# A change to a kernel

A Trainium2 kernel in raw Bass. Each change is traced through the code before it is run; then its result is given, and at the end why.

## The inputs

From the reference program:

~~~python
kernel_name = 'mk_xattn_ffn_d1_seqx_r4_f78b94'
~~~

The reference program's inputs, by name, type and shape:

~~~text
x: float32 [4, 512, 256]
ctx_1024: float32 [4, 1024, 256]
mask_BxS2_ik0: int32 [4, 1024]
L0_xattn_w_q: float32 [256, 256]
L0_xattn_w_k: float32 [256, 256]
L0_xattn_w_v: float32 [256, 256]
L0_xattn_w_o: float32 [256, 256]
L0_ffn_ln1_weight: float32 [256]
L0_ffn_ln1_bias: float32 [256]
L0_ffn_ln2_weight: float32 [256]
L0_ffn_ln2_bias: float32 [256]
L0_ffn_qkv_weight: float32 [384, 256]
L0_ffn_proj_weight: float32 [256, 256]
L0_ffn_router_weight: float32 [8, 256]
L0_ffn_moe_w1: float32 [8, 256, 512]
L0_ffn_moe_w2: float32 [8, 512, 256]
~~~

## The kernel

This version passes the check below. Parts that the changes do not touch are left out, as marked.

~~~python
import numpy as np
import collections
import concourse.bass as bass
from concourse import mybir
from contextlib import ExitStack
F32 = mybir.dt.float32
F32R = mybir.dt.float32r
BF16 = mybir.dt.bfloat16
I32 = mybir.dt.int32
U32 = mybir.dt.uint32
ALU = mybir.AluOpType
ACT = mybir.ActivationFunctionType
AX = mybir.AxisListType
P = 128
B, SQ, SK, D = 4, 512, 1024, 256
H, DK = 16, 16
KC = D // P
QT, KT = SQ // P, SK // P
NT = B * QT
# ... lines 20 to 32 left out
def attention_order():
    def maxes(quad):
        return [("max", quad, hp, qt, kh) for hp in range(2) for qt in range(QT) for kh in range(2)] + [("nm", quad), ("mxt", quad)]
    before = [("rate", 0), ("xn", 0), ("w", "q"), ("c", 0, 1), ("w", "k"), ("xT", 0), ("k", 0, 1, 0), ("k", 0, 1, 1), ("rope", 0, 1), ("c", 0, 0),
# ... lines 37 to 58 left out
    def place(time):
# ... lines 60 to 62 left out
        first, last = when(max(8 * (quad - 1) - LEAD, 0)), when(8 * quad - LEAD)
# ... lines 64 to 78 left out
    after = [("moments", 0), ("out", QUADS - 1), ("oT", B - 1), ("oP", B - 1, 0), ("oP", B - 1, 1)]
    order = before + [j for now in steps for what, j in now if what in ("job", "finish")] + after
    index = {j: n for n, j in enumerate(order)}
    assert len(index) == len(timed) + len(before) + len(after)
    for b in range(1, B):
        assert index[("xT", b)] < index[("out", 4 * (b - 1))]
        assert b < 2 or index[("oT", b - 2)] < index[("xn", b)] and index[("oP", b - 2, 1)] < index[("xT", b)]
# ... lines 86 to 92 stand in the diff
    def sem(name):
        return ctx.enter_context(nc.semaphore(name))
# ... lines 95 to 99 left out
    keep = [sb(f"keep{i}", [P, 512]) for i in range(2)]
    stats = sb("stats", [P, NT, 6])
# ... lines 102 to 104 left out
    rstd = sb("rstd", [P, NT])
# ... lines 106 to 125 left out
    ones = outT[0:2, :]
# ... lines 127 to 132 left out
    x_in = [sem(f"x_in{b}") for b in range(B)]
    w_in = {w: sem(f"w{w}_in") for w in "qkvo"}
    ident_in, mask_in = sem("ident_in"), sem("mask_in")
    tab_in = [sem(f"tab_in{i}") for i in range(2)]
    c_in, first_in, quad_in = sem("c_in"), sem("first_in"), sem("quad_in")
    ones_set, ones_in, mask_set = sem("ones_set"), sem("ones_in"), sem("mask_set")
    shut_out = [sem(f"shut_out{b}") for b in range(B)]
    keep_in = [sem(f"keep_in{i}") for i in range(2)]
    stack_in = [sem(f"stack_in{i}") for i in range(3)]
# ... lines 142 to 148 stand in the diff
    score_ready, exp_done, pv_done, outT_set = sem("score_ready"), sem("exp_done"), sem("pv_done"), sem("outT_set")
# ... lines 150 to 173 left out
    for now in group_steps:
# ... lines 175 to 178 left out
    def by_pe(j):
        return pe_done, pe_no[j]
    def by_act(j):
        return act_done, act_no[j]
# ... lines 183 to 195 left out
        return by_act(j) if in_ring(j) and not (j[0] in ("q", "k") and turned_by_dve(j)) else by_dve(j)
# ... lines 197 to 213 left out
    def kept(j):
# ... lines 215 to 354 left out
    def _(pool):
        steps = [0]
        def step(ins):
            steps[0] += 1
            ins.then_inc(pool_step, 1)
        def settle():
            pool.wait_ge(pool_step, steps[0])
# ... lines 362 to 371 left out
        for j in order:
# ... lines 373 to 384 left out
            else:
                b, part = j[1:]
# ... lines 387 to 397 left out
        def fetch(n):
            src, chunks, cols, _ = pieces[n]
# ... lines 400 to 420 left out
    def _(act):
        def load_weight(w):
            act.dma_start(wraw[w], io["w" + w].rearrange("(k p) n -> p k n", p=P)).then_inc(w_in[w], 16)
        load_weight("q")
        load_weight("k")
# ... lines 426 to 431 stand in the diff
                tiles = slice(0, QT) if j[1] == 0 else slice(QT, NT)
# ... lines 433 to 436 left out
            if kind == "w":
                act.wait_ge(w_in[j[1]], 16)
                nc.scalar.activation(w_hi[j[1]][:, :, :], wraw[j[1]], ACT.Copy).then_inc(act_done, 1)
                return
            act.wait_ge(*by_pe(j))
            slot = slot_of(j)
            if kind in ("xT", "oT"):
# ... lines 444 to 446 left out
                dst, src = xT_hi[:, :, :], slot[:, :, :]
            elif kind in ("q", "k"):
                b, part, eo = (j[1], 2, j[2]) if kind == "q" else j[1:]
# ... lines 450 to 452 left out
                dst, src = turn_a[set_of(b, part)][:, eo, :], slot
            elif kind == "v":
# ... lines 455 to 460 left out
                dst, src = vaug[b % 2][:, kt:kt + 2, :, 0:DK], slot.rearrange("p (k h d) -> p k h d", k=2, h=H)
            else:
# ... lines 463 to 465 left out
                dst, src = mxp[:, :], slot[0:8, :]
            nc.scalar.activation(dst, src, ACT.Copy).then_inc(act_done, 1)
        def exponential(n):
# ... lines 469 to 471 left out
            nc.scalar.activation(probs[:, n % NP, :], narrow[ring_no["score", n] % 3][:, :], ACT.Exp, scale=DK ** -0.5).then_inc(exp_done, 1)
        def take_out(quad):
            act.wait_ge(pv_done, 8 * (quad + 1))
            if quad >= 1:
                act.wait_ge(*by_pe(("out", quad - 1)))
            nc.scalar.activation(outT[:, :], values[:, :], ACT.Copy).then_inc(outT_set, 1)
        for j in before:
            job(j)
        act.wait_ge(ones_in, 12 * 16)
# ... lines 481 to 487 stand in the diff
                elif what == "weigh" and j % 8 == 7:
                    take_out(j // 8)
                elif what in ("job", "finish"):
                    job(j)
# ... lines 492 to 497 stand in the diff
        def step(ins):
            steps[0] += 1
            ins.then_inc(dve_step, 1)
        def settle():
            dve.wait_ge(dve_step, steps[0])
# ... lines 503 to 520 left out
        for j in order:
# ... lines 522 to 565 left out
            elif kind == "rope":
                b, part = j[1:]
# ... lines 568 to 617 left out
    def _(pe):
        pe.wait_ge(ident_in, 16)
        def product(out, left, right, part=None):
# ... lines 621 to 713 left out
        def score(n):
# ... lines 715 to 721 left out
            nc.tensor.matmul(narrow[ring_no["score", n] % 3][:, :], kst[u % 3][r:r + R_ALL, h, P * kt:P * kt + P],
                             qst[u % 3][r:r + R_ALL, h, :], start=True, stop=True).then_inc(score_ready, 1)
# ... lines 724 to 739 left out
        for now in group_steps:
# ... lines 741 to 754 left out
E_, F, EH = 8, 512, 4
FC = F // P
REP = H // EH
QKV = D + 2 * EH * DK
LEAST = -3.4028234663852886e38
# ... lines 760 to 770 stand in the diff
        needs[item] = [i for i in after if i[1] >= 0]
    for j in range(QT):
        add(("first", j), ("rates", 0), ("T", j - 1, KC - 1))
        add(("keep", j), ("rates", 0), ("res", j - 2), ("n2", j - 2), ("qkvout", j, B - 1))
        for k in range(KC):
            add(("T", j, k), ("first", j), ("Thi", j, 0) if k else ("Thi", j - 1, KC - 1))
            add(("Thi", j, k), ("T", j, k), ("qkv", j - 1, B - 1), ("Tlo", j - 1, k))
# ... lines 778 to 784 stand in the diff
            add(("qkvout", j, s), ("qkv", j, s), ("mix", j - 2, B - 1), ("v0", j - 2))
# ... lines 786 to 795 left out
        add(("shares", j), ("exps", j))
        add(("res", j), ("hadd", j, 1), ("hadd", j, 0))
# ... lines 798 to 810 stand in the diff
        ready = [i for i in needs if i not in ended and all(n in ended for n in needs[i])]
        def begin(i):
            return max([free[work[i[0]][0]]] + [ended[n] + 0.25 for n in needs[i]])
        item = min(ready, key=lambda i: (begin(i), i[1]))
        engine, cost = work[item[0]]
        free[engine] = ended[item] = begin(item) + cost
        order.append((begin_of(ended, item, cost), item))
# ... lines 818 to 824 stand in the diff
    def sb(name, shape, dt=F32):
        return ctx.enter_context(nc.sbuf_tensor(name, shape, dt))
# ... lines 827 to 837 stand in the diff
    stats = sb("stats2", [P, B, 6])
# ... lines 839 to 868 stand in the diff
    proj_bank = narrow[2]
    router_bank, rank_bank, total_bank = values[:, 0:B * E_], values[:, B * E_:2 * B * E_], values[:, 2 * B * E_:2 * B * E_ + E_]
    xv = xt[:, :, :].rearrange("p (s t) d -> p s t d", s=B)
# ... lines 872 to 884 stand in the diff
            if item[0] in kinds:
# ... lines 886 to 889 left out
    def by_pe(*item):
        return pe_done, pe_no[item]
    def by_act(*item):
        return act_done, act_no[item]
    def by_dve(*item):
        return dve_done, dve_no[item]
    def shared(j, s, a):
# ... lines 897 to 902 stand in the diff
    @block.sync
    def _(sp):
        def load_expert(e):
            for i, (hi, lo) in enumerate((w1, w2)):
                for n, dst in enumerate((hi, lo)):
                    sp.dma_start(dst[:, e, :, :].rearrange("p k n -> p (k n)").bitcast(F32), split_dram[("w1", "w2")[i]][e][n]).then_inc(expert_in, 16)
        sp.dma_start(lncol[:, :, :], io["lncol"]).then_inc(first_in, 16)
# ... lines 910 to 936 stand in the diff
    @block.gpsimd
    def _(pool):
        sum_rows = out.rearrange("(s t p) d -> t p s d", s=B, p=P)
        for item in order:
            if item[0] == "res":
                j = item[1]
                pool.wait_ge(*by_dve("hadd", j, 0))
                pool.wait_ge(*by_dve("hadd", j, 1))
                pool.wait_ge(x_out, 16 * QT)
                pool.dma_start(sum_rows[j], hs[j % 2][:, :, :], accum_op=ALU.add).then_inc(sum_out[j], 16)
# ... lines 947 to 957 stand in the diff
            kind = item[0]
            if kind == "root":
                j, r = item[1:]
                act.wait_ge(*by_dve(("moments", "again", "stats")[r], j))
                if r < 2:
                    nc.scalar.activation(std1[:, :, :], var1[:, :, :], ACT.Sqrt).then_inc(act_done, 1)
                else:
                    nc.scalar.activation(std[:, :], varc[:, :], ACT.Sqrt).then_inc(act_done, 1)
            elif kind == "first":
                j = item[1]
                act.wait_ge(*by_dve("rates", 0))
                if j > 0:
                    act.wait_ge(*by_pe("T", j - 1, KC - 1))
# ... lines 971 to 999 left out
            elif kind == "Ahi":
                j, c = item[1:]
                act.wait_ge(*by_pe("ao", j, B - 1))
                if j > 0:
                    act.wait_ge(*by_pe("proj", j - 1, B - 1))
                nc.scalar.activation(aT_hi[:, c, :], ao_banks[c], ACT.Copy).then_inc(act_done, 1)
            elif kind == "keep":
                j = item[1]
                if j > 1:
                    act.wait_ge(*by_act("n2", j - 2))
# ... lines 1010 to 1012 left out
                last.then_inc(act_done, 1)
# ... lines 1014 to 1031 stand in the diff
    @block.vector
    def _(dve):
        steps = [0]
        def step(ins):
            steps[0] += 1
            ins.then_inc(dve_step, 1)
        def settle():
            dve.wait_ge(dve_step, steps[0])
# ... lines 1040 to 1048 left out
        for item in order:
# ... lines 1050 to 1084 left out
            elif kind == "score":
                j, s = item[1:]
                part = prod[:, SLOT[s]:SLOT[s] + s + 1, :]
# ... lines 1088 to 1130 left out
            elif kind == "rn":
                j = item[1]
                dve.wait_ge(*by_act("root", j, 2))
                if j > 0:
                    dve.wait_ge(*by_act("n2", j - 1))
# ... lines 1136 to 1141 stand in the diff
                lv = router_bank.rearrange("p (s e) -> p s e", e=E_)
                step(nc.vector.tensor_reduce(lmax[:, :], lv, axis=AX.X, op=ALU.max))
                settle()
                last = nc.vector.tensor_tensor(logits[:, :, :], lv, per_tile(lmax[:, :]), ALU.subtract)
            elif kind == "gates":
# ... lines 1147 to 1153 stand in the diff
                    step(nc.vector.max(best[:, s, :], logits[:, s, :]))
# ... lines 1155 to 1162 left out
            elif kind == "place":
# ... lines 1164 to 1167 left out
                dve.wait_ge(*by_pe("rank", j))
# ... lines 1169 to 1175 stand in the diff
                step(nc.vector.tensor_tensor(base[(j + 1) % 2][:, :], base[j % 2][:, :], total_bank, ALU.add))
                settle()
# ... lines 1178 to 1184 stand in the diff
        step(nc.vector.tensor_copy(tiles_i[:, :], tiles_f[:, :]))
        settle()
        step(nc.vector.tensor_scalar(tiles_i[:, :], tiles_i[:, :], 7, None, ALU.arith_shift_right))
# ... lines 1188 to 1210 stand in the diff
        def product(dst, hi, lo, cols, w_hi, w_lo):
# ... lines 1212 to 1215 left out
        def token_tile(s):
            return slice(P * s, P * s + P)
        for item in order:
# ... lines 1219 to 1221 left out
            j = item[1]
# ... lines 1223 to 1233 stand in the diff
                pe.wait_ge(small_in[0], 32)
                if (j, s) >= (0, 2):
                    pe.wait_ge(*by_act("qkvout", j - (s < 2), (s + 2) % B))
                last = product(qkv_banks[s % 2], yT_hi, yT_lo, token_tile(s), qkvw_hi, qkvw_lo)
            elif kind == "ao":
                s = item[2]
                pe.wait_ge(*(by_dve("mix", j, s) if s > 0 else by_act("v0", j)))
                if j > 0:
                    pe.wait_ge(*by_dve("Alo", j - 1, KC - 1))
# ... lines 1243 to 1245 left out
            elif kind == "proj":
# ... lines 1247 to 1249 left out
                if (j, s) >= (0, 2):
                    pe.wait_ge(*by_dve("hadd", j - (s < 2), 1 - s // 2))
                last = product(proj_bank[:, D * (s % 2):D * (s % 2) + D], aT_hi, aT_lo, token_tile(s), projw_hi, projw_lo)
            elif kind == "router":
                pe.wait_ge(*by_act("full2", j, KC - 1))
                pe.wait_ge(router_in, 16)
                if j > 0:
                    pe.wait_ge(*by_dve("place", j - 1))
                for s in range(B):
                    for k in range(KC):
                        last = nc.tensor.matmul(router_bank[:, E_ * s:E_ * s + E_], full2[:, k, token_tile(s)], router[:, k, :], start=k == 0, stop=k == KC - 1)
# ... lines 1261 to 1284 stand in the diff
    hT_hi, hT_lo = ([sb(f"h_{n}{i}", [P, FC, P], F32R) for i in range(2)] for n in ("hi", "lo"))
    res = [sb(f"res{i}", [P, D]) for i in range(SLOTS)]
    y_banks = [wide[0][:, i, 0:D].rearrange("p (k t) -> p k t", k=KC) for i in range(2)]
# ... lines 1288 to 1331 stand in the diff
            act.wait_ge(y_turned, n + 1)
# ... lines 1333 to 1355 left out
                split_y(n + 1)
# ... lines 1357 to 1362 stand in the diff
        def split_h(n):
            dve.wait_ge(h_hi_set, n + 1)
# ... lines 1365 to 1379 stand in the diff
        weigh(TILES - 1)
# ... lines 1381 to 1387 stand in the diff
                last = nc.tensor.transpose(y_banks[n % 2][:, k, :], y[n % SLOTS][:, P * k:P * k + P], ident[:, :])
            last.then_inc(y_turned, 1)
# ... lines 1390 to 1417 left out
        experts = {0: load(0)}
# ... lines 1419 to 1427 left out
def tables():
# ... lines 1429 to 1431 left out
    turn = np.stack([c, s], axis=1).reshape(P, 2, 2, 512).transpose(0, 2, 1, 3)
# ... lines 1433 to 1445 stand in the diff
        wide = [ctx.enter_context(nc.psum_tensor(f"wide{i}", [P, 2, 512], F32)) for i in range(2)]
        narrow = [ctx.enter_context(nc.psum_tensor(f"narrow{i}", [P, 512], F32)) for i in range(3)]
        values = ctx.enter_context(nc.psum_tensor("values", [P, 512], F32))
        ident = ctx.enter_context(nc.sbuf_tensor("ident", [P, P], F32))
        mv1 = ctx.enter_context(nc.sbuf_tensor("mv1", [P, QT, B, 2], F32))
# ... lines 1451 to 1468 stand in the diff
    a = {k: np.asarray(v) for k, v in inputs.items()}
    T = np.ascontiguousarray
    arrays = {
# ... lines 1472 to 1481 left out
        "lncol": T(np.stack([a["L0_ffn_ln1_weight"], a["L0_ffn_ln1_bias"], a["L0_ffn_ln2_weight"],
# ... lines 1483 to 1489 stand in the diff
    r = _run(nc, [{"in_" + n: v for n, v in arrays.items()}], core_ids=[0])
    return r.results[0]["out"].reshape(B, SQ, D)
~~~

## The check

Each version is built for the chip and then run in the instruction-level simulator with its race detector on. The run must end, and the outputs must be finite and agree with the reference within bounds. A version can fail by a data race, a semaphore race, a deadlock, NaN or inf, wrong values, a read of memory that it has not written, or a refusal by the build. The simulator fills memory that was never written with NaN and refuses most reads of bytes that still belong to an earlier tile.

## Change 1, to the kernel above

~~~diff
--- before.py
+++ after.py
@@ -86,7 +86,9 @@
         assert index[("q", b, 1)] < index.get(("oT", b - 1), len(order))
         assert all(index[("v", b - 1, g, 1)] < index[("c", b, g)] for g in range(2))
     return order, index, before, steps, after
-def cross_attention(nc, ctx, io, xt, wide, narrow, values, ident, mv1, split_dram):
+FILL = 2048
+FILL_AT = range(33, 33 + 3 * 20, 3)
+def cross_attention(nc, ctx, io, xt, wide, narrow, values, ident, mv1, split_dram, list_dram):
     order, index, before, group_steps, after = attention_order()
     def sb(name, shape, dt=F32):
         return ctx.enter_context(nc.sbuf_tensor(name, shape, dt))
@@ -142,7 +144,7 @@
     split_in, split_out = [[sem(f"split_{n}{i}") for i in range(3)] for n in ("in", "out")]
     maxrow_in = [sem(f"maxrow_in{i}") for i in range(2)]
     turned_out = [sem(f"turned_out{i}") for i in range(3)]
-    values_prepared = sem("values_prepared")
+    values_prepared, filled = sem("values_prepared"), sem("filled")
     var_set, std_set = sem("var_set"), sem("std_set")
     dve_step, pool_step = sem("dve_step"), sem("pool_step")
     pe_done, dve_done, act_done, pool_done = sem("pe_done"), sem("dve_done"), sem("act_done"), sem("pool_done")
@@ -426,6 +428,10 @@
         act.dma_start(ident[:, :], io["ident"]).then_inc(ident_in, 16)
         for w in "vo":
             load_weight(w)
+        def fill(i):
+            a, z = FILL * i, min(FILL * i + FILL, ROWS // P * WIDE)
+            act.dma_start(list_dram.rearrange("(p a) c -> p (a c)", p=P)[:, a:z].bitcast(F32),
+                          io["w1"].rearrange("e d f -> (e d f)").rearrange("(p n) -> p n", p=P)[:, 0:z - a]).then_inc(filled, 16)
         def job(j):
             kind = j[0]
             if kind == "rate":
@@ -481,7 +487,9 @@
         act.wait_ge(*sets_stored(("rope", 0, 2)))
         for w in ("v", "o"):
             act.wait_ge(*by_pool(("w", w)))
-        for now in group_steps:
+        for g, now in enumerate(group_steps):
+            if g in FILL_AT:
+                fill(FILL_AT.index(g))
             for what, j in now:
                 if what == "score":
                     exponential(j)
@@ -492,6 +500,7 @@
         take_out(QUADS - 1)
         for j in after:
             job(j)
+        act.wait_ge(filled, 16 * len(FILL_AT))
     @block.vector
     def _(dve):
         steps = [0]
@@ -760,11 +769,13 @@
 TOKENS = B * SQ
 TILES = 2 * TOKENS // P + E_ - 1
 ROWS = (E_ - 1) * TOKENS + TILES * P
+WIDE = D + 2
+FAR = 1 << 24
 def second_block_order():
     work = {"moments": ("DVE", 2.2), "root": ("ACT", 0.3), "again": ("DVE", 0.8), "rates": ("DVE", 0.8), "first": ("ACT", 2.1), "T": ("PE", 0.7), "Thi": ("ACT", 1.3), "Tlo": ("DVE", 0.7),
             "qkv": ("PE", 1.3), "qkvout": ("ACT", 0.5), "score": ("DVE", 2.0), "top": ("DVE", 0.9), "exps": ("ACT", 0.6), "shares": ("DVE", 1.4), "v0": ("ACT", 0.4), "mix": ("DVE", 1.2),
             "ao": ("PE", 1.6), "Ahi": ("ACT", 0.6), "Alo": ("DVE", 0.7), "keep": ("ACT", 2.1), "proj": ("PE", 1.0), "hadd": ("DVE", 0.7), "res": ("POOL", 1.0),
-            "stats": ("DVE", 2.1), "rn": ("DVE", 0.4), "n2": ("ACT", 2.1), "T2": ("PE", 0.7), "full2": ("ACT", 0.7), "router": ("PE", 1.3), "lsub": ("DVE", 0.5),
+            "stats": ("DVE", 2.1), "rn": ("DVE", 0.4), "n2": ("ACT", 2.1), "twin": ("DVE", 0.8), "T2": ("PE", 0.7), "full2": ("ACT", 0.7), "router": ("PE", 1.3), "lsub": ("DVE", 0.5),
             "rexp": ("ACT", 0.4), "gates": ("DVE", 2.0), "rank": ("PE", 0.8), "place": ("DVE", 1.5), "scatter": ("POOL", 8.5)}
     needs = {("moments", 0): [], ("root", 0, 0): [("moments", 0)], ("again", 0): [("root", 0, 0)], ("root", 0, 1): [("again", 0)], ("rates", 0): [("root", 0, 1)]}
     def add(item, *after):
@@ -778,7 +789,7 @@
             add(("Tlo", j, k), ("Thi", j, k))
             add(("Ahi", j, k), ("ao", j, B - 1), ("proj", j - 1, B - 1))
             add(("Alo", j, k), ("Ahi", j, k))
-            add(("T2", j, k), ("n2", j), ("full2", j, 0) if k else ("full2", j - 1, KC - 1))
+            add(("T2", j, k), ("n2", j), (("Thi", j, 1) if j == QT - 1 else ("full2", j, 0)) if k else ("full2", j - 1, KC - 1))
             add(("full2", j, k), ("T2", j, k), ("router", j - 1))
         for s in range(B):
             add(("qkv", j, s), ("Tlo", j, KC - 1), ("qkvout", j - (s < 2), (s + 2) % B))
@@ -798,13 +809,14 @@
         add(("stats", j), ("hadd", j, 1), ("hadd", j, 0), ("rn", j - 1))
         add(("root", j, 2), ("stats", j))
         add(("rn", j), ("root", j, 2), ("n2", j - 1))
-        add(("n2", j), ("rn", j), ("T2", j - 1, KC - 1))
+        add(("n2", j), ("rn", j), ("scatter", j - 2))
+        add(("twin", j), ("n2", j))
         add(("router", j), ("full2", j, 0), ("full2", j, KC - 1), ("lsub", j - 1), ("place", j - 1))
         add(("lsub", j), ("router", j), ("place", j - 1))
         add(("rexp", j), ("lsub", j))
         add(("gates", j), ("rexp", j))
         add(("rank", j), ("gates", j))
-        add(("place", j), ("rank", j))
+        add(("place", j), ("rank", j), ("twin", j))
         add(("scatter", j), ("place", j), ("scatter", j - 1))
     free, ended, order = collections.Counter(), {}, []
     while len(ended) < len(needs):
@@ -818,7 +830,7 @@
     return [item for _, item in sorted(order, key=lambda x: x[0])]
 def begin_of(ended, item, cost):
     return ended[item] - cost
-def second_block(nc, ctx, io, xt, wide, narrow, values, w1, w2, split_dram, ident, lncol, mv1, y_dram, meta_dram, out, table):
+def second_block(nc, ctx, io, xt, wide, narrow, values, w1, w2, split_dram, ident, lncol, mv1, list_dram, out, table, keep, far):
     order = second_block_order()
     index = {item: n for n, item in enumerate(order)}
     (w1_hi, w1_lo), (w2_hi, w2_lo) = w1, w2
@@ -827,11 +839,13 @@
     def sem(name):
         return ctx.enter_context(nc.semaphore(name))
     router = sb("router", [P, KC, E_])
-    qkvw_hi, qkvw_lo = sb("qkvw_hi", [P, KC, QKV], F32R), sb("qkvw_lo", [P, KC, QKV], F32R)
-    projw_hi, projw_lo = sb("projw_hi", [P, KC, D], F32R), sb("projw_lo", [P, KC, D], F32R)
-    below, every = sb("below", [P, P]), sb("every", [P, 1])
+    qkvw_hi = w2_hi[:, E_ - 1, :, :].rearrange("p f d -> p (f d)")[:, 0:KC * QKV].rearrange("p (k n) -> p k n", k=KC)
+    qkvw_lo = w2_lo[:, E_ - 1, :, :].rearrange("p f d -> p (f d)")[:, 0:KC * QKV].rearrange("p (k n) -> p k n", k=KC)
+    projw_hi, projw_lo = w2_hi[:, E_ - 2, 0:KC, :], w2_lo[:, E_ - 2, 0:KC, :]
+    below, every = sb("below", [P, P], BF16), sb("every", [P, P], BF16)
     iota = sb("iota", [P, E_])
-    steps39, upto = sb("steps39", [1, TILES]), sb("upto", [1, E_, E_])
+    steps39, upto = sb("steps39", [P, TILES]), sb("upto", [P, E_, E_])
+    lane = sb("lane", [P, 1])
     var1, std1 = sb("var1", [P, QT, B]), sb("std1", [P, QT, B])
     rate1, rate2 = sb("rate1", [P, QT, B]), sb("rate2", [P, QT, B])
     shift1, shift2 = sb("shift1", [P, QT, B]), sb("shift2", [P, QT, B])
@@ -839,30 +853,31 @@
     mv = sb("mv2", [P, B, 2])
     varc, std, rstd, shift = (sb(n, [P, B]) for n in ("varc2", "std2", "rstd2", "shift2c"))
     hs = [sb(f"h{i}", [P, B, D]) for i in range(2)]
-    norm, n2 = sb("norm", [P, B, D]), sb("n2", [P, B, D])
+    norm = sb("norm", [P, B, D])
+    lists = [sb(f"lists{i}", [P, 2, B, WIDE]) for i in range(2)]
     full, full2 = sb("full", [P, KC, 512]), sb("full2", [P, KC, 512])
     yT_hi, yT_lo = w1_hi[:, E_ - 2, :, :], w1_lo[:, E_ - 2, :, :]
     aT_hi, aT_lo = w1_hi[:, E_ - 1, :, :], w1_lo[:, E_ - 1, :, :]
     qkvs = [sb(f"qkv{i}", [P, B, QKV]) for i in range(2)]
     SLOT = (0, 1, 3, 6)
     prod = sb("prod", [P, 10, D])
-    stats1 = n2[:, 0, 0:QT * 6].rearrange("p (t n) -> p t n", n=6)
+    stats1 = norm[:, 0, 0:QT * 6].rearrange("p (t n) -> p t n", n=6)
     sc, share = sb("sc", [P, B, B, H]), sb("share", [P, B - 1, B, H])
     top, den = sb("top", [P, B - 1, H]), sb("den", [P, B - 1, H])
     logits = sb("logits", [P, B, E_])
     lmax, gsum = sb("lmax", [P, B]), sb("gsum", [P, B])
     best = sb("best", [P, B, 8])
     which = sb("which", [P, B, 8], U32)
-    chosen, both = sb("chosen", [P, 2, B, E_]), sb("both", [P, B, E_])
+    chosen, both = sb("chosen", [P, 2, B, E_]), sb("both", [P, B, E_], BF16)
     base = [sb(f"base{i}", [P, E_]) for i in range(2)]
     pos, posf = sb("pos", [P, B, E_]), sb("posf", [P, 2, B])
     rows_to = sb("rows_to", [P, QT, 2, B], U32)
-    meta = sb("meta", [P, QT, 2, B, 2], U32)
-    many = sb("many", [1, E_])
-    tiles_i, tiles_f, ends = sb("tiles_i", [1, E_], I32), sb("tiles_f", [1, E_]), sb("ends", [1, E_])
-    before = prod[0:1, 0:2, :].rearrange("p s d -> p (s d)")[:, 0:TILES * (E_ - 1)].rearrange("p (n e) -> p n e", e=E_ - 1)
-    stride = sb("stride", [1, E_ - 1])
-    found = prod[0:1, 3, 0:2 * TILES].rearrange("p (r n) -> p r n", r=2)
+    tokid = sb("tokid", [P, QT, 2, B], U32)
+    many = sb("many", [P, E_])
+    tiles_i, tiles_f, ends = sb("tiles_i", [P, E_], I32), sb("tiles_f", [P, E_]), sb("ends", [P, E_])
+    before, farther, shorter = (prod[:, i:i + 2, :].rearrange("p s d -> p (s d)")[:, 0:TILES * (E_ - 1)].rearrange("p (n e) -> p n e", e=E_ - 1) for i in (0, 2, 4))
+    stride, fewer = sb("stride", [P, E_ - 1]), sb("fewer", [P, E_ - 1])
+    found, past = prod[:, 6, 0:2 * TILES].rearrange("p (r n) -> p r n", r=2), prod[:, 7, 0:TILES]
     T_bank, T2_bank = narrow[0:2]
     qkv_banks = [wide[0][:, i, 0:QKV] for i in range(2)]
     ao_banks = [wide[1][:, i, :] for i in range(2)]
@@ -872,13 +887,13 @@
     pe_done, act_done, dve_done = sem("pe_done2"), sem("act_done2"), sem("dve_done2")
     dve_step = sem("dve_step2")
     first_in, const_in, router_in, small_in = sem("lncol_in"), sem("const_in2"), sem("router_in"), [sem("wqkv_in"), sem("wproj_in")]
-    expert_in, y_out, x_out, pad_out = sem("expert_in"), sem("y_out"), sem("x_out"), sem("pad_out")
+    expert_in, x_out = sem("expert_in"), sem("x_out")
     sum_out = [sem(f"sum_out{j}") for j in range(QT)]
     scattered = [sem(f"scattered{j}") for j in range(QT)]
     table_set = sem("table_set")
     ON_PE = ("T", "qkv", "ao", "proj", "T2", "router", "rank")
     ON_ACT = ("root", "first", "Thi", "qkvout", "exps", "v0", "Ahi", "keep", "n2", "full2", "rexp")
-    ON_DVE = ("moments", "again", "rates", "Tlo", "score", "top", "shares", "mix", "Alo", "hadd", "stats", "rn", "lsub", "gates", "place")
+    ON_DVE = ("moments", "again", "rates", "Tlo", "score", "top", "shares", "mix", "Alo", "hadd", "stats", "rn", "lsub", "gates", "place", "twin")
     def counted(kinds):
         n, out = 0, {}
         for item in order:
@@ -897,6 +912,8 @@
         return qkvs[j % 2][:, s, a:a + EH * DK].rearrange("p (g r d) -> p g r d", g=EH, r=1).to_broadcast([P, EH, REP, DK])
     def value(j, s):
         return shared(j, s, D + EH * DK)
+    def turned_bank(j, k):
+        return T_bank if (j, k) == (QT - 1, 1) else T2_bank
     def by_group(a):
         return a.rearrange("p (g r d) -> p g r d", g=EH, r=REP)
     block = ctx.enter_context(nc.Block())
@@ -910,27 +927,20 @@
         for i, (name, hi, lo) in enumerate((("wqkv", qkvw_hi, qkvw_lo), ("wproj", projw_hi, projw_lo))):
             for n, dst in enumerate((hi, lo)):
                 sp.dma_start(dst[:, :, :].rearrange("p k n -> p (k n)").bitcast(F32), split_dram[name][n]).then_inc(small_in[i], 16)
-        for tile, name in ((iota, "iota"), (base[0], "region"), (below, "below"), (every, "every"), (steps39, "steps39")):
+        for tile, name in ((iota, "iota"), (base[0], "region"), (below.bitcast(mybir.dt.uint16), "below"), (every.bitcast(mybir.dt.uint16), "every"), (steps39, "steps39"), (lane, "lane")):
             sp.dma_start(tile[:, :], io[name]).then_inc(const_in, 16)
-        sp.dma_start(meta[:, :, :, :, :], io["metaid"]).then_inc(const_in, 16)
+        sp.dma_start(tokid[:, :, :, :], io["tokid"]).then_inc(const_in, 16)
         sp.dma_start(upto[:, :, :], io["upto"]).then_inc(const_in, 16)
         sp.dma_start(router[:, :, :], io["router"].rearrange("(k p) n -> p k n", p=P)).then_inc(router_in, 16)
         sum_rows = out.rearrange("(s t p) d -> t p s d", s=B, p=P)
-        y_rows = y_dram.rearrange("(s t p) d -> t p s d", s=B, p=P)
         for j in range(QT):
             sp.dma_start(sum_rows[j], xv[:, :, j, :]).then_inc(x_out, 16)
-        sp.dma_start(meta_dram.rearrange("(a b) c -> a (b c)", b=P), io["padrows"].rearrange("(a b) c -> a (b c)", b=P)).then_inc(pad_out, 16)
         for e in range(E_ - 2):
             load_expert(e)
-        for j in range(QT):
-            if j == QT - 1:
-                sp.wait_ge(*by_pe("proj", j, B - 1))
-                for e in range(E_ - 2, E_):
-                    load_expert(e)
-            sp.wait_ge(*by_act("n2", j))
-            sp.dma_start(y_rows[j], n2[:, :, :]).then_inc(y_out, 16)
+        sp.wait_ge(*by_pe("proj", QT - 1, B - 1))
+        for e in range(E_ - 2, E_):
+            load_expert(e)
         sp.wait_ge(expert_in, 64 * E_)
-        sp.wait_ge(y_out, 16 * QT)
         for j in range(QT):
             sp.wait_ge(sum_out[j], 16)
             sp.wait_ge(scattered[j], 16 * 8)
@@ -947,11 +957,10 @@
             elif item[0] == "scatter":
                 j = item[1]
                 pool.wait_ge(*by_dve("place", j))
-                pool.wait_ge(pad_out, 16)
                 for i in range(2):
                     for s in range(B):
-                        pool.indirect_dma_start(meta_dram, bass.IndirectOffsetOnAxis(rows_to[:, j, i, s:s + 1], 0),
-                                                meta[:, j, i, s, :], None).then_inc(scattered[j], 16)
+                        pool.indirect_dma_start(list_dram, bass.IndirectOffsetOnAxis(rows_to[:, j, i, s:s + 1], 0),
+                                                lists[j % 2][:, i, s, :].bitcast(U32), None).then_inc(scattered[j], 16)
     @block.scalar
     def _(act):
         for item in order:
@@ -1014,18 +1023,18 @@
             elif kind == "n2":
                 j = item[1]
                 act.wait_ge(*by_dve("rn", j))
-                if j > 0:
-                    act.wait_ge(*by_pe("T2", j - 1, KC - 1))
-                    act.wait_ge(y_out, 16 * j)
+                if j > 1:
+                    act.wait_ge(*by_pe("T2", j - 2, KC - 1))
+                    act.wait_ge(scattered[j - 2], 16 * 8)
                 for s in range(B):
-                    last = nc.scalar.activation(n2[:, s, :], hs[j % 2][:, s, :], ACT.Identity, scale=rstd[:, s:s + 1], bias=shift[:, s:s + 1])
+                    last = nc.scalar.activation(lists[j % 2][:, 0, s, 0:D], hs[j % 2][:, s, :], ACT.Identity, scale=rstd[:, s:s + 1], bias=shift[:, s:s + 1])
                 last.then_inc(act_done, 1)
             elif kind == "full2":
                 j, k = item[1:]
                 act.wait_ge(*by_pe("T2", j, k))
                 if j > 0:
                     act.wait_ge(*by_pe("router", j - 1))
-                nc.scalar.activation(full2[:, k, :], T2_bank[:, :], ACT.Identity, scale=lncol[:, 2, k:k + 1], bias=lncol[:, 3, k:k + 1]).then_inc(act_done, 1)
+                nc.scalar.activation(full2[:, k, :], turned_bank(j, k)[:, :], ACT.Identity, scale=lncol[:, 2, k:k + 1], bias=lncol[:, 3, k:k + 1]).then_inc(act_done, 1)
             elif kind == "rexp":
                 act.wait_ge(*by_dve("lsub", item[1]))
                 nc.scalar.activation(logits[:, :, :], logits[:, :, :], ACT.Exp).then_inc(act_done, 1)
@@ -1136,6 +1145,15 @@
                 step(nc.vector.reciprocal(rstd[:, :], std[:, :]))
                 settle()
                 last = nc.vector.scalar_tensor_tensor(out=shift[:, :], in0=mv[:, :, 0], scalar=-1.0, in1=rstd[:, :], op0=ALU.mult, op1=ALU.mult)
+            elif kind == "twin":
+                j = item[1]
+                dve.wait_ge(*by_act("n2", j))
+                if j == 0:
+                    dve.wait_ge(const_in, 16 * 8)
+                if j > 1:
+                    dve.wait_ge(scattered[j - 2], 16 * 8)
+                step(nc.vector.tensor_copy(lists[j % 2][:, :, :, D].bitcast(U32), tokid[:, j, :, :]))
+                last = nc.vector.tensor_copy(lists[j % 2][:, 1, :, 0:D], lists[j % 2][:, 0, :, 0:D])
             elif kind == "lsub":
                 j = item[1]
                 dve.wait_ge(*by_pe("router", j))
@@ -1147,7 +1165,7 @@
                 j = item[1]
                 dve.wait_ge(*by_act("rexp", j))
                 if j == 0:
-                    dve.wait_ge(const_in, 16 * 7)
+                    dve.wait_ge(const_in, 16 * 8)
                 else:
                     dve.wait_ge(*by_pe("rank", j - 1))
                 for s in range(B):
@@ -1169,7 +1187,7 @@
                 step(nc.vector.tensor_tensor(pos[:, :, :], rank_bank.rearrange("p (s e) -> p s e", e=E_), over_tiles(base[j % 2][:, :]), ALU.add))
                 settle()
                 step(nc.vector.tensor_tensor(chosen[:, :, :, :], chosen[:, :, :, :], pos[:, :, :].unsqueeze(1).to_broadcast([P, 2, B, E_]), ALU.mult))
-                step(nc.vector.tensor_tensor(meta[:, j, :, :, 1].bitcast(F32), best[:, :, 0:2].rearrange("p s i -> p i s"),
+                step(nc.vector.tensor_tensor(lists[j % 2][:, :, :, D + 1], best[:, :, 0:2].rearrange("p s i -> p i s"),
                                              lmax[:, :].unsqueeze(1).to_broadcast([P, 2, B]), ALU.mult))
                 settle()
                 step(nc.vector.tensor_reduce(posf[:, :, :], chosen[:, :, :, :], axis=AX.X, op=ALU.add))
@@ -1178,7 +1196,7 @@
                 last = nc.vector.tensor_copy(rows_to[:, j, :, :], posf[:, :, :])
             last.then_inc(dve_done, 1)
         dve.wait_ge(dve_done, own)
-        step(nc.vector.scalar_tensor_tensor(out=many[:, :], in0=iota[0:1, :], scalar=-1.0 * TOKENS, in1=base[QT % 2][0:1, :], op0=ALU.mult, op1=ALU.add))
+        step(nc.vector.scalar_tensor_tensor(out=many[:, :], in0=iota[:, :], scalar=-1.0 * TOKENS, in1=base[QT % 2][:, :], op0=ALU.mult, op1=ALU.add))
         settle()
         step(nc.vector.tensor_scalar_add(tiles_f[:, :], many[:, :], P - 1.0))
         settle()
@@ -1188,23 +1206,33 @@
         settle()
         step(nc.vector.tensor_copy(tiles_f[:, :], tiles_i[:, :]))
         settle()
-        step(nc.vector.tensor_tensor(upto[:, :, :], upto[:, :, :], tiles_f[:, :].unsqueeze(1).to_broadcast([1, E_, E_]), ALU.mult))
+        step(nc.vector.tensor_tensor(upto[:, :, :], upto[:, :, :], tiles_f[:, :].unsqueeze(1).to_broadcast([P, E_, E_]), ALU.mult))
         settle()
         step(nc.vector.tensor_reduce(ends[:, :], upto[:, :, :], axis=AX.X, op=ALU.add))
+        step(nc.vector.tensor_tensor(fewer[:, :], many[:, 0:E_ - 1], many[:, 1:E_], ALU.subtract))
         step(nc.vector.tensor_scalar(stride[:, :], tiles_f[:, 0:E_ - 1], -1.0 * P, 1.0 * TOKENS, ALU.mult, ALU.add))
         settle()
-        step(nc.vector.tensor_tensor(before[:, :, :], steps39[:, :].unsqueeze(2).to_broadcast([1, TILES, E_ - 1]),
-                                     ends[:, 0:E_ - 1].unsqueeze(1).to_broadcast([1, TILES, E_ - 1]), ALU.is_ge))
-        settle()
+        step(nc.vector.tensor_tensor(before[:, :, :], steps39[:, :].unsqueeze(2).to_broadcast([P, TILES, E_ - 1]),
+                                     ends[:, 0:E_ - 1].unsqueeze(1).to_broadcast([P, TILES, E_ - 1]), ALU.is_ge))
+        step(nc.vector.scalar_tensor_tensor(out=fewer[:, :], in0=tiles_f[:, 0:E_ - 1], scalar=-1.0 * P, in1=fewer[:, :], op0=ALU.mult, op1=ALU.add))
+        settle()
+        step(nc.vector.tensor_tensor(farther[:, :, :], before[:, :, :], stride[:, :].unsqueeze(1).to_broadcast([P, TILES, E_ - 1]), ALU.mult))
+        step(nc.vector.tensor_tensor(shorter[:, :, :], before[:, :, :], fewer[:, :].unsqueeze(1).to_broadcast([P, TILES, E_ - 1]), ALU.mult))
         step(nc.vector.tensor_reduce(found[:, 0, :], before[:, :, :], axis=AX.X, op=ALU.add))
         settle()
-        step(nc.vector.tensor_tensor(before[:, :, :], before[:, :, :], stride[:, :].unsqueeze(1).to_broadcast([1, TILES, E_ - 1]), ALU.mult))
-        settle()
-        step(nc.vector.tensor_reduce(found[:, 1, :], before[:, :, :], axis=AX.X, op=ALU.add))
+        step(nc.vector.tensor_reduce(found[:, 1, :], farther[:, :, :], axis=AX.X, op=ALU.add))
+        step(nc.vector.tensor_reduce(past[:, :], shorter[:, :, :], axis=AX.X, op=ALU.add))
         settle()
         step(nc.vector.scalar_tensor_tensor(out=found[:, 1, :], in0=steps39[:, :], scalar=1.0 * P, in1=found[:, 1, :], op0=ALU.mult, op1=ALU.add))
-        settle()
-        nc.vector.tensor_copy(table[:, :, :], found[:, :, :]).then_inc(table_set, 1)
+        step(nc.vector.scalar_tensor_tensor(out=past[:, :], in0=steps39[:, :], scalar=1.0 * P, in1=past[:, :], op0=ALU.mult, op1=ALU.add))
+        step(nc.vector.tensor_tensor(lane[:, :], lane[:, :], many[:, 0:1], ALU.subtract))
+        settle()
+        nc.vector.tensor_copy(table[:, :, :], found[0:1, :, :]).then_inc(table_set, 1)
+        step(nc.vector.tensor_scalar(past[:, :], past[:, :], lane[:, 0:1], None, ALU.add))
+        settle()
+        step(nc.vector.tensor_scalar(keep[:, :], past[:, :], 0.0, -1.0, ALU.is_lt, ALU.mult))
+        step(nc.vector.tensor_scalar(far[:, :], past[:, :], 0.0, 1.0 * FAR, ALU.is_ge, ALU.mult))
+        settle()
         dve.wait_ge(table_set, 1)
     @block.tensor
     def _(pe):
@@ -1223,11 +1251,14 @@
             if kind in ("T", "T2"):
                 k = item[2]
                 pe.wait_ge(*by_act("first" if kind == "T" else "n2", j))
-                if (j, k) > (0, 0):
+                bank = T_bank if kind == "T" else turned_bank(j, k)
+                if kind == "T2" and (j, k) == (QT - 1, 1):
+                    pe.wait_ge(*by_act("Thi", j, 1))
+                elif (j, k) > (0, 0):
                     pe.wait_ge(*by_act("Thi" if kind == "T" else "full2", j - (k == 0), KC - 1 if k == 0 else 0))
-                src = norm if kind == "T" else n2
                 for s in range(B):
-                    last = nc.tensor.transpose((T_bank if kind == "T" else T2_bank)[:, token_tile(s)], src[:, s, P * k:P * k + P], ident[:, :])
+                    src = norm[:, s, :] if kind == "T" else lists[j % 2][:, 0, s, 0:D]
+                    last = nc.tensor.transpose(bank[:, token_tile(s)], src[:, P * k:P * k + P], ident[:, :])
             elif kind == "qkv":
                 s = item[2]
                 pe.wait_ge(*by_dve("Tlo", j, KC - 1))
@@ -1261,24 +1292,22 @@
             else:
                 pe.wait_ge(*by_dve("gates", j))
                 chosen_by = both[:, :, :].rearrange("p s e -> p (s e)")
-                ones = every[:, :].to_broadcast([P, P])
+                ones = every[:, :]
                 nc.tensor.matmul(rank_bank, below[:, :], chosen_by, start=True, stop=False)
                 for d in range(1, B):
                     nc.tensor.matmul(rank_bank[:, E_ * d:], ones, chosen_by[:, 0:E_ * (B - d)], start=False, stop=d == B - 1)
                 for s in range(B):
                     last = nc.tensor.matmul(total_bank, ones, both[:, s, :], start=s == 0, stop=s == B - 1)
             last.then_inc(pe_done, 1)
-AHEAD = 4
 SLOTS = 6
-LISTS = 12
-def experts_block(nc, ctx, wide, narrow, values, w1, w2, ident, lncol, y_dram, meta_dram, out, table):
+def experts_block(nc, ctx, wide, narrow, values, w1, w2, ident, lncol, list_dram, out, table, keep, far):
     (w1_hi, w1_lo), (w2_hi, w2_lo) = w1, w2
     def sb(name, shape, dt=F32):
         return ctx.enter_context(nc.sbuf_tensor(name, shape, dt))
     def sem(name):
         return ctx.enter_context(nc.semaphore(name))
-    row = [sb(f"row{i}", [P, 2], U32) for i in range(LISTS)]
-    y = [sb(f"y{i}", [P, D]) for i in range(SLOTS)]
+    y = [sb(f"y{i}", [P, WIDE]) for i in range(SLOTS)]
+    token = [sb(f"token{i}", [P, 1], U32) for i in range(SLOTS)]
     yT = [sb(f"y_full{i}", [P, KC, P]) for i in range(2)]
     yT_hi, yT_lo = ([sb(f"y_{n}{i}", [P, KC, P], F32R) for i in range(2)] for n in ("hi", "lo"))
     act_out = [sb(f"gelu{i}", [P, F]) for i in range(2)]
@@ -1288,44 +1317,27 @@
     up_banks = [wide[1][:, i, :] for i in range(2)]
     h_banks = [narrow[i][:, :].rearrange("p (f t) -> p f t", f=FC) for i in range(2)]
     down_banks = [narrow[2][:, 0:D], values[:, 0:D]]
-    blank = sem("blank")
-    row_in = [sem(f"row_in{i}") for i in range(LISTS)]
     y_in = [sem(f"y_in{i}") for i in range(SLOTS)]
     y_turned, up_done, h_turned, down_done = sem("y_turned"), sem("up_done"), sem("h_turned"), sem("down_done")
     y_hi_set, y_lo_set, gelu_set, h_hi_set, h_lo_set, res_set = (sem(n) for n in ("y_hi_set", "y_lo_set", "gelu_set", "h_hi_set", "h_lo_set", "res_set"))
-    added = sem("added")
+    added, kept, token_set = sem("added"), sem("kept"), sem("token_set")
     block = ctx.enter_context(nc.Block())
     @block.sync
     def _(sp):
         for n in range(TILES):
             start = sp.value_load(table[0:1, 1, n:n + 1], min_val=0, max_val=ROWS - P)
-            if n >= LISTS:
-                sp.wait_ge(added, 16 * (n - LISTS + 1))
-            sp.dma_start(row[n % LISTS][:, :], meta_dram[bass.ds(start, P), :]).then_inc(row_in[n % LISTS], 16)
+            if n >= SLOTS:
+                sp.wait_ge(res_set, n - SLOTS + 1)
+            sp.dma_start(y[n % SLOTS][:, :].bitcast(U32), list_dram[bass.ds(start, P), :]).then_inc(y_in[n % SLOTS], 16)
         sp.wait_ge(added, 16 * TILES)
     @block.gpsimd
     def _(pool):
-        for i in range(SLOTS):
-            nc.gpsimd.memset(y[i][:, :], 0.0).then_inc(blank, 1)
-        pool.wait_ge(blank, SLOTS)
-        def gather(n):
-            pool.wait_ge(row_in[n % LISTS], 16 * (n // LISTS + 1))
-            if n >= SLOTS:
-                pool.wait_ge(y_turned, n - SLOTS + 1)
-            pool.indirect_dma_start(y[n % SLOTS][:, :], None, y_dram, bass.IndirectOffsetOnAxis(row[n % LISTS][:, 0:1], 0),
-                                    bounds_check=TOKENS - 1, oob_is_err=False).then_inc(y_in[n % SLOTS], 16)
-        def add(n):
+        for n in range(TILES):
             pool.wait_ge(res_set, n + 1)
             if n > 0:
                 pool.wait_ge(added, 16 * n)
-            pool.indirect_dma_start(out, bass.IndirectOffsetOnAxis(row[n % LISTS][:, 0:1], 0), res[n % SLOTS][:, :], None,
+            pool.indirect_dma_start(out, bass.IndirectOffsetOnAxis(token[n % SLOTS][:, 0:1], 0), res[n % SLOTS][:, :], None,
                                     bounds_check=TOKENS - 1, oob_is_err=False, compute_op=ALU.add).then_inc(added, 16)
-        for n in range(AHEAD):
-            gather(n)
-        for n in range(TILES):
-            if n + AHEAD < TILES:
-                gather(n + AHEAD)
-            add(n)
     @block.scalar
     def _(act):
         def split_y(n):
@@ -1357,6 +1369,13 @@
         split_h(TILES - 1)
     @block.vector
     def _(dve):
+        def mask(n):
+            dve.wait_ge(y_in[n % SLOTS], 16 * (n // SLOTS + 1))
+            nc.vector.tensor_tensor(y[n % SLOTS][:, :].bitcast(I32), y[n % SLOTS][:, :].bitcast(I32), keep[:, n:n + 1].to_broadcast([P, WIDE]), ALU.bitwise_and).then_inc(kept, 1)
+            if n >= SLOTS:
+                dve.wait_ge(added, 16 * (n - SLOTS + 1))
+            dve.wait_ge(kept, n + 1)
+            nc.vector.tensor_tensor(token[n % SLOTS][:, :], y[n % SLOTS][:, D:D + 1].bitcast(U32), far[:, n:n + 1], ALU.bitwise_or).then_inc(token_set, 1)
         def split_y(n):
             dve.wait_ge(y_hi_set, n + 1)
             nc.vector.tensor_tensor(yT_lo[n % 2][:, :, :], yT[n % 2][:, :, :], yT_hi[n % 2][:, :, :].bitcast(F32), ALU.subtract).then_inc(y_lo_set, 1)
@@ -1365,15 +1384,20 @@
             nc.vector.tensor_tensor(hT_lo[n % 2][:, :, :], h_banks[n % 2], hT_hi[n % 2][:, :, :].bitcast(F32), ALU.subtract).then_inc(h_lo_set, 1)
         def weigh(n):
             dve.wait_ge(down_done, n + 1)
+            dve.wait_ge(token_set, n + 1)
             if n >= SLOTS:
                 dve.wait_ge(added, 16 * (n - SLOTS + 1))
-            nc.vector.tensor_scalar(res[n % SLOTS][:, :], down_banks[n % 2], row[n % LISTS][:, 1:2].bitcast(F32), None, ALU.mult).then_inc(res_set, 1)
+            nc.vector.tensor_scalar(res[n % SLOTS][:, :], down_banks[n % 2], y[n % SLOTS][:, D + 1:D + 2], None, ALU.mult).then_inc(res_set, 1)
+        mask(0)
+        mask(1)
         split_y(0)
         for n in range(TILES):
             if n > 0:
                 split_h(n - 1)
             if n + 1 < TILES:
                 split_y(n + 1)
+            if n + 2 < TILES:
+                mask(n + 2)
             if n > 0:
                 weigh(n - 1)
         split_h(TILES - 1)
@@ -1381,7 +1405,7 @@
     @block.tensor
     def _(pe):
         def turn_y(n):
-            pe.wait_ge(y_in[n % SLOTS], 16 * (n // SLOTS + 1))
+            pe.wait_ge(kept, n + 1)
             if n >= 2:
                 pe.wait_ge(y_lo_set, n - 1)
             for k in range(KC):
@@ -1433,13 +1457,12 @@
     rows = np.arange(P, dtype=np.float32)
     experts = np.arange(E_, dtype=np.float32)
     token = np.arange(P)[:, None, None] + P * np.arange(QT)[None, :, None] + SQ * np.arange(B)[None, None, :]
-    meta = np.zeros((P, QT, 2, B, 2), dtype=np.uint32)
-    meta[:, :, :, :, 0] = token[:, :, None, :]
-    unused = np.stack([np.full(ROWS, TOKENS), np.zeros(ROWS, dtype=np.int64)], axis=1)
+    tokid = np.broadcast_to(token[:, :, None, :], (P, QT, 2, B)).astype(np.uint32)
+    one = np.uint16(0x3F80)
     return {"tab": np.ascontiguousarray(turn), "ident": np.eye(P, dtype=np.float32), "iota": np.tile(experts, (P, 1)),
-            "region": np.tile(TOKENS * experts, (P, 1)), "below": (rows[:, None] < rows[None, :]).astype(np.float32),
-            "every": np.ones((P, 1), dtype=np.float32), "metaid": meta, "steps39": np.arange(TILES, dtype=np.float32)[None, :],
-            "upto": (experts[None, :, None] >= experts[None, None, :]).astype(np.float32), "padrows": unused.astype(np.uint32)}
+            "region": np.tile(TOKENS * experts, (P, 1)), "below": np.where(rows[:, None] < rows[None, :], one, np.uint16(0)),
+            "every": np.full((P, P), one), "tokid": np.ascontiguousarray(tokid), "steps39": np.tile(np.arange(TILES, dtype=np.float32), (P, 1)), "lane": rows[:, None],
+            "upto": np.tile((experts[None, :, None] >= experts[None, None, :]).astype(np.float32), (P, 1, 1))}
 def program(nc, io, out):
     with ExitStack() as ctx:
         xt = ctx.enter_context(nc.sbuf_tensor("xt", [P, NT, D], F32))
@@ -1451,18 +1474,19 @@
         split_dram = {n: [nc.dram_tensor(f"{n}_{half}", [P, size], F32, kind="Internal").ap() for half in ("hi", "lo")] for n, size in (("wqkv", KC * QKV), ("wproj", KC * D))}
         for n in ("w1", "w2"):
             split_dram[n] = [[nc.dram_tensor(f"{n}_{half}{e}", [P, KC * F], F32, kind="Internal").ap() for half in ("hi", "lo")] for e in range(E_)]
-        y_dram = nc.dram_tensor("y_rows", [TOKENS, D], F32, kind="Internal").ap()
-        meta_dram = nc.dram_tensor("meta_rows", [ROWS, 2], U32, kind="Internal").ap()
+        list_dram = nc.dram_tensor("list_rows", [ROWS, WIDE], U32, kind="Internal").ap()
         with ExitStack() as part:
-            cross_attention(nc, part, io, xt, wide, narrow, values, ident, mv1, split_dram)
+            cross_attention(nc, part, io, xt, wide, narrow, values, ident, mv1, split_dram, list_dram)
         w1 = [ctx.enter_context(nc.sbuf_tensor(f"w1_{n}", [P, E_, KC, F], F32R)) for n in ("hi", "lo")]
         w2 = [ctx.enter_context(nc.sbuf_tensor(f"w2_{n}", [P, E_, FC, D], F32R)) for n in ("hi", "lo")]
         table = ctx.enter_context(nc.sbuf_tensor("table", [1, 2, TILES], I32))
+        keep = ctx.enter_context(nc.sbuf_tensor("keep", [P, TILES], I32))
+        far = ctx.enter_context(nc.sbuf_tensor("far", [P, TILES], U32))
         lncol = ctx.enter_context(nc.sbuf_tensor("lncol", [P, 4, KC], F32))
         with ExitStack() as part:
-            second_block(nc, part, io, xt, wide, narrow, values, w1, w2, split_dram, ident, lncol, mv1, y_dram, meta_dram, out, table)
+            second_block(nc, part, io, xt, wide, narrow, values, w1, w2, split_dram, ident, lncol, mv1, list_dram, out, table, keep, far)
         with ExitStack() as part:
-            experts_block(nc, part, wide, narrow, values, w1, w2, ident, lncol, y_dram, meta_dram, out, table)
+            experts_block(nc, part, wide, narrow, values, w1, w2, ident, lncol, list_dram, out, table, keep, far)
 def kernel(**inputs):
     import concourse.bacc as _bacc
     from concourse.bass_utils import run_bass_kernel_spmd as _run
@@ -1483,7 +1507,7 @@
                              a["L0_ffn_ln2_bias"]]).reshape(4, KC, P).transpose(2, 0, 1)),
         **tables(),
     }
-    nc = _bacc.Bacc("TRN2", target_bir_lowering=False, num_devices=1)
+    nc = _bacc.Bacc("TRN2", target_bir_lowering=False, num_devices=1, dynamic_dma_scratch_size=8192)
     io = {n: nc.dram_tensor("in_" + n, v.shape, mybir.dt.from_np(v.dtype), kind="ExternalInput").ap() for n, v in arrays.items()}
     out = nc.dram_tensor("out", (B * SQ, D), F32, kind="ExternalOutput").ap()
     program(nc, io, out)
~~~

### Trace

1. Hunks in order.
- `cross_attention` gains `list_dram`, `FILL = 2048`, `FILL_AT`, semaphore `filled`, and `fill(i)`: ACT-queue DMAs from `w1` into `list_dram`, with a final wait.
- `WIDE = 258`, `FAR = 1 << 24`; a new DVE item `twin`; new needs for `T2`, `n2`, `place`.
- `qkvw_*` and `projw_*` become views of `w2` experts 7 and 6. `below`, `every`, `both` become BF16. Table tiles grow to 128 partitions; `lane` and `tokid` are new.
- `n2` is replaced by `lists[2]` `[P, 2, B, 258]`; `stats1` moves into `norm`; `before`, `farther`, `shorter`, `found`, `past` are views of `prod`.
- `y_out`, `pad_out` go; `const_in` counts 8; `turned_bank` sends `("T2", 3, 1)` to `narrow[0]`.
- The scatter sends `lists` rows to `list_dram`; the DVE tail forms `keep` and `far`.
- Experts block: plain loads into `y`, new `mask`, `token`, `kept`, `token_set`; the gather and `row` go. Scratch size 8192.

2. Does `fill` cover `list_dram`? `TILES = 32 + 7 = 39`, `ROWS = 14336 + 4992 = 19328`, 151 rows a partition, `151 * 258 = 38958` words. `FILL_AT` is 33, 36, ..., 90, twenty entries. Trip 0 writes 0:2048, trip 18 writes 36864:38912, trip 19 writes 38912:38958. The source holds `8*256*512/128 = 8192` columns, enough. `act.wait_ge(filled, 320)` needs `group_steps` to reach index 90. `8 * (quad + 1)` over 16 quads gives 128 counts of `pv_done`; the lines that group them are left out. Scatters come in the next block, after that wait.

3. Do the weight views collide with expert loads? The first loop loads experts 0 to 5 only. `KC * QKV = 768` fits in `FC * D = 1024`. Experts 6 and 7 load after `sp.wait_ge(*by_pe("proj", QT - 1, B - 1))`, the last reader of `projw`. Every `qkv` item precedes it on the PE, and the Trainium skill, "PSUM — Partial Sum Buffer", states that matmuls complete in program order. The views are free by then.

4. `const_in`: six tiles, `tokid` and `upto` make 8 DMAs, 128 counts. Both `twin` and `gates` wait for `16 * 8`, the full count. `rank` reads `below` and `every` behind `gates`; the tail reads `lane` later on DVE. The bitcast loads are uint16 to uint16, so SP casts nothing.

5. `stats1` in `norm`: written by `moments`, and `first` writes `norm` only after `by_dve("rates", 0)`, which follows `moments` through `root` and `again`. That chain orders the reuse.

6. Reuse of `lists[j % 2]`. `n2` for j = 2 waits `T2(0, 1)` and `scattered[0] >= 128` (8 DMAs). Scatter 0 follows `place` 0, which follows `twin` 0 on DVE, so the `twin` read of half 0 is over. `twin` writes column 256 and half 1, `place` writes column 257, `n2` writes half 0 columns 0:256: all 258 columns of both halves have a writer. The scatter waits `by_dve("place", j)`. The column-256 copy is a `step`, and the `settle()` calls inside `place` cover it. The half-1 copy increments `dve_done` before `place` does, so the count includes it.

7. The `y_out` wait that is removed also guarded `hs`? `n2` only reads `hs`; `keep` still waits `by_act("n2", j - 2)`. `rn` still waits `n2(j - 1)` for `rstd` and `shift`. Only the removed `n2` tile lost a guard.

8. Banks for j = 3. `("T2", 3, 1)` writes `T_bank` after `by_act("Thi", 3, 1)`, the last `Thi`. Does DVE `Tlo` read the bank? The passing `T` waits only on `Thi` before it overwrites `T_bank`, so `Tlo` cannot read it; besides, `n2(3)` lies downstream of `qkv(3)`, which waits `Tlo`. `full2(3, 0)` reads `narrow[1]` while the PE writes `narrow[0]`: different banks. `router` waits only `by_act("full2", j, 1)`; does `full2(3, 0)` come first on ACT? `router` needs both in the order, and `full2(3, 0)` is ready no later unless `T2(3, 1)` is placed first. Ties in `min` go to the earlier entry of `needs`, k = 0, and `T2(3, 0)` needs `full2(2, 1)`. That item is upstream of nothing in `n2(3)` by print, so the order of costs decides; `n2(3)` lies behind a whole attention round for j = 3, and k = 0 first is the expected placement. For j ≤ 2, `T2(j, 0)` waits `full2(j - 1, 1)` as the needs say.

9. Schedule cycles? `n2(j)` needs `scatter(j - 2)`, whose ancestors are round j − 2 or earlier. Every new wait matches a need or its ancestor: `twin(j)` waits `scattered[j - 2]` through `n2(j)`. Pool items `res` and `scatter` follow the same sorted order, so no wait points forward.

10. BF16 rank matmuls: both operands are BF16 with 0 and 1, output fp32 in PSUM. The flags are unchanged. `total_bank` with `start=s == 0` comes after the `rank_bank` group ends, so its bits are no longer needed.

11. Tail arithmetic. With t tiles and m tokens per expert, `fewer[e] = m[e] - m[e+1] - 128*t[e]`. For tile n of expert E the sum telescopes: `past = 128n + m0 - mE - 128*start_E`, and adding `lane - m0` gives `128*(n - start_E) + p - mE`. Negative means a live row: `keep = -1`, `far = 0`. Otherwise `keep = 0`, `far = 2^24`, exact in fp32. Spare tiles fall to expert 7 with large offsets and are masked; `start = 128n + E*2048 - 128*start_E` stays under `7*2048 + 128*38 = ROWS - P`. Views take `prod` rows 0–1, 2–3, 4–5, 6, 7; 273 ≤ 512. Each read follows a `settle()`: `fewer` twice, `farther`, `shorter`, `past`, `lane`. `found[0:1]` is read after one. The last `settle()` completes `keep` and `far` before the block ends.

12. Experts loop. The load of `y[0]` for n = 6 waits `res_set >= 1`. `weigh(0)` is the last reader; it follows `down_done` (so the transpose is over) and `token_set >= 1`. `mask(n)` waits `y_in` at `16 * (n // 6 + 1)`, one DMA in flight per slot. The token write waits `kept >= n + 1` and, for n = 6, `added >= 16`. Adds are serialised by `added >= 16 * n`, so that count is unambiguous. On trip n = 4 the DVE runs `mask(6)` before `weigh(3)`; it needs `res_set >= 1` and `added >= 16`, both from `weigh(0)` on trip 1. The last mask is 38 on trip 36, needing `res_set >= 33`, from trip 33. `turn_y` waits `kept`. The add reads `token` behind `res_set`, which follows `token_set`.

13. Masked rows become zero bits, weight 0, token `2^24 > 2047`, skipped by `oob_is_err=False`. The Trainium skill, "DVE: scalar operands, raw-bit mode, write accounting and state across instructions", gives AND and OR as exact on 32 bits. All three operands are 32-bit integers in SBUF. Live tokens are unique within one expert's tile.

14. Space: `lists` add 16512 bytes, `n2` frees 4096, the four weight tiles free 10240, `below` saves 256 and `every` gains 252; the scratch shrinks by the new argument. The total is not formed here. On whether 8192 holds the scatter descriptors the Trainium skill does not say.

15. No certain fault was found. The riskiest new access is the reload of `y[n % SLOTS]` and rewrite of `lists[j % 2]`, closed by `sp.wait_ge(res_set, n - SLOTS + 1)` and `act.wait_ge(scattered[j - 2], 16 * 8)`. Open points are the `full2` order of step 8, space, and the length of `group_steps`. The forecast is a pass.

Verdict before the run: it passes the check (chance of passing: 62 in 100).

### Result

The version passed the check. It also gave the right result on a Trainium2 chip.

## Why change 1 passed

A near version read memory that it had not written, or went out of bounds:

~~~text
RuntimeError: Attempt to read data for DRAM tensor list_rows accessed memory that's partially uninitialized
~~~

From that version to this one:

~~~diff
--- before.py
+++ after.py
@@ -87,5 +87,7 @@
         assert all(index[("v", b - 1, g, 1)] < index[("c", b, g)] for g in range(2))
     return order, index, before, steps, after
-def cross_attention(nc, ctx, io, xt, wide, narrow, values, ident, mv1, split_dram):
+FILL = 2048
+FILL_AT = range(33, 33 + 3 * 20, 3)
+def cross_attention(nc, ctx, io, xt, wide, narrow, values, ident, mv1, split_dram, list_dram):
     order, index, before, group_steps, after = attention_order()
     def sb(name, shape, dt=F32):
@@ -143,5 +145,5 @@
     maxrow_in = [sem(f"maxrow_in{i}") for i in range(2)]
     turned_out = [sem(f"turned_out{i}") for i in range(3)]
-    values_prepared = sem("values_prepared")
+    values_prepared, filled = sem("values_prepared"), sem("filled")
     var_set, std_set = sem("var_set"), sem("std_set")
     dve_step, pool_step = sem("dve_step"), sem("pool_step")
@@ -427,4 +429,8 @@
         for w in "vo":
             load_weight(w)
+        def fill(i):
+            a, z = FILL * i, min(FILL * i + FILL, ROWS // P * WIDE)
+            act.dma_start(list_dram.rearrange("(p a) c -> p (a c)", p=P)[:, a:z].bitcast(F32),
+                          io["w1"].rearrange("e d f -> (e d f)").rearrange("(p n) -> p n", p=P)[:, 0:z - a]).then_inc(filled, 16)
         def job(j):
             kind = j[0]
@@ -482,5 +488,7 @@
         for w in ("v", "o"):
             act.wait_ge(*by_pool(("w", w)))
-        for now in group_steps:
+        for g, now in enumerate(group_steps):
+            if g in FILL_AT:
+                fill(FILL_AT.index(g))
             for what, j in now:
                 if what == "score":
@@ -493,4 +501,5 @@
         for j in after:
             job(j)
+        act.wait_ge(filled, 16 * len(FILL_AT))
     @block.vector
     def _(dve):
@@ -1468,5 +1477,5 @@
         list_dram = nc.dram_tensor("list_rows", [ROWS, WIDE], U32, kind="Internal").ap()
         with ExitStack() as part:
-            cross_attention(nc, part, io, xt, wide, narrow, values, ident, mv1, split_dram)
+            cross_attention(nc, part, io, xt, wide, narrow, values, ident, mv1, split_dram, list_dram)
         w1 = [ctx.enter_context(nc.sbuf_tensor(f"w1_{n}", [P, E_, KC, F], F32R)) for n in ("hi", "lo")]
         w2 = [ctx.enter_context(nc.sbuf_tensor(f"w2_{n}", [P, E_, FC, D], F32R)) for n in ("hi", "lo")]
~~~

`list_rows` holds `ROWS` = 7·2048 + 39·128 = 19328 rows of 258 words. The scatters write only 2·2048 = 4096 of them, one for each token and chosen expert. The experts loop loads whole tiles with `list_dram[bass.ds(start, P), :]`, so an expert's last, partly filled tile and every spare tile take in rows that no scatter wrote. `mask` clears those rows, but only after the load has read them.

The rule comes from the check and the message: a plain load like this one may not read bytes of an internal DRAM tensor that were never written, whatever is done with them later. The near version had no other writer of `list_rows` and was refused with "partially uninitialized"; the message names no instruction, and the reader is likely that load.

This version adds `fill(i)`. Each partition holds 151 · 258 = 38958 words; twenty DMAs cover them, nineteen of 2048 and a last of 46 (38912:38958). `act.wait_ge(filled, 16 * len(FILL_AT))` waits for 320, the full count, so every fill has landed before the attention block ends and the scatters, in the next block, overwrite the live rows. The filler is raw `w1` data; `keep` and `far` zero it and push its token past `bounds_check`. Whether the near version gives right values on a chip: not run.

The trace in hindsight. Step 2 decided it: the cover of 38958 words and the wait for 320 recount correctly, though it never said that the tile loads read unscattered rows, which is what `fill` is for. The byte counts of step 14 hold: the four weight tiles free 2·3072 + 2·2048 = 10240, and `lists` adds 16512. Steps 2 (length of `group_steps`), 5 (`moments`) and 8 (`Tlo`, placement of `full2(3, 0)`) rested on left-out lines or a guess. The result settles the length of `group_steps`, the space, the 8192 scratch and the `full2` order for this build.

To carry over. When fixed-size tile loads replace a bounds-checked gather from a DRAM list that a scatter fills only in part, check that every row a load can reach has a writer, and that the full completion count of those writes is awaited before the scatter; masking after the load does not satisfy the check.
